# A change to a kernel

A Trainium2 kernel in raw Bass. Each change is traced through the code before it is run; then its result is given, and at the end why.

## The inputs

The reference program's inputs, by name, type and shape:

~~~text
x: float32 [1, 128, 256]
ctx_1024: float32 [1, 12544, 256]
mask_BxS2_ff1: float32 [1, 12544]
mask_BxSxS2_bk0: bool [1, 128, 12544]
L0_xattn_gamma_x: float32 [256]
L0_xattn_beta_x: float32 [256]
L0_xattn_gamma_l: float32 [256]
L0_xattn_beta_l: float32 [256]
L0_xattn_Wq: float32 [256, 512]
L0_xattn_Wkv: float32 [256, 1024]
L0_xattn_Wo: float32 [512, 256]
L0_attn_W_in: float32 [1024, 256]
L0_attn_conv_w: float32 [512, 1, 4]
L0_attn_conv_b: float32 [512]
L0_attn_A_log: float32 [512, 16]
L0_attn_D: float32 [512]
L0_attn_W_out: float32 [256, 512]
L0_ffn_shared_w1: float32 [256, 1024]
L0_ffn_shared_b1: float32 [1024]
L0_ffn_shared_w2: float32 [1024, 256]
L0_ffn_shared_b2: float32 [256]
L0_ffn_router_w: float32 [256, 8]
L0_ffn_router_b: float32 [8]
L0_ffn_exp_w1: float32 [8, 256, 1024]
L0_ffn_exp_b1: float32 [8, 1024]
L0_ffn_exp_w2: float32 [8, 1024, 256]
L0_ffn_exp_b2: float32 [8, 256]
L1_xattn_wq: float32 [256, 256]
L1_xattn_bq: float32 [256]
L1_xattn_wk: float32 [256, 256]
L1_xattn_bk: float32 [256]
L1_xattn_wv: float32 [256, 256]
L1_xattn_bv: float32 [256]
L1_attn_time_mix_k: float32 [1, 1, 256]
L1_attn_time_mix_v: float32 [1, 1, 256]
L1_attn_time_mix_r: float32 [1, 1, 256]
L1_attn_time_mix_g: float32 [1, 1, 256]
L1_attn_time_decay: float32 [16]
L1_attn_time_faaaa: float32 [16]
L1_attn_W_r: float32 [256, 256]
L1_attn_W_k: float32 [256, 256]
L1_attn_W_v: float32 [256, 256]
L1_attn_W_g: float32 [256, 256]
L1_attn_W_o: float32 [256, 256]
L1_attn_ln_w: float32 [256]
L1_attn_ln_b: float32 [256]
L1_ffn_W1: float32 [8, 256, 1024]
L1_ffn_b1: float32 [8, 1024]
L1_ffn_W2: float32 [8, 1024, 256]
L1_ffn_b2: float32 [8, 256]
L1_ffn_Wr: float32 [256, 8]
L1_ffn_br: float32 [8]
L2_xattn_ln_g: float32 [256]
L2_xattn_ln_b: float32 [256]
L2_xattn_w_in: float32 [1024, 256]
L2_xattn_wp_w1: float32 [128, 256]
L2_xattn_wp_b1: float32 [128]
L2_xattn_wp_ln_g: float32 [128]
L2_xattn_wp_ln_b: float32 [128]
L2_xattn_wp_w2: float32 [3, 128]
L2_xattn_wp_b2: float32 [3]
L2_xattn_w_out: float32 [256, 1024]
L2_xattn_b_out: float32 [256]
L2_attn_W_in: float32 [256, 1024]
L2_attn_W_conv: float32 [512, 1, 4]
L2_attn_b_conv: float32 [512]
L2_attn_W_xproj: float32 [512, 48]
L2_attn_W_dt: float32 [16, 512]
L2_attn_b_dt: float32 [512]
L2_attn_A_log: float32 [512, 16]
L2_attn_D: float32 [512]
L2_attn_W_out: float32 [512, 256]
L2_ffn_w1: float32 [256, 128]
L2_ffn_b1: float32 [128]
L2_ffn_w2: float32 [128, 8]
L2_ffn_b2: float32 [8]
L2_ffn_expert_W: float32 [8, 256, 256]
L2_ffn_expert_b: float32 [8, 256]
L3_attn_Wq: float32 [256, 256]
L3_attn_bq: float32 [256]
L3_attn_Wk: float32 [256, 256]
L3_attn_bk: float32 [256]
L3_attn_Wv: float32 [256, 256]
L3_attn_bv: float32 [256]
L3_ffn_W1: float32 [8, 256, 1024]
L3_ffn_b1: float32 [8, 1024]
L3_ffn_W2: float32 [8, 1024, 256]
L3_ffn_b2: float32 [8, 256]
~~~

## The kernel

This version passes the check below. Parts that the changes do not touch are left out, as marked.

~~~python
from contextlib import ExitStack
import numpy as np
import concourse.bass as bass
from concourse import mybir
P = 128
DIM = 256
DC = DIM // P
BANK = 512
EPS = 1e-5
ALU = mybir.AluOpType
ACT = mybir.ActivationFunctionType
AX = mybir.AxisListType
# ... lines 13 to 15 left out
MAX_CHUNK = 448
TILES = 7
# ... lines 18 to 29 left out
class Stage:
    def __init__(self, nc, name):
        self.nc, self.name = nc, name
        self.memory, self.sems, self.unstarted = ExitStack(), {}, []
# ... lines 34 to 36 left out
    def sb(self, name, shape, dt=F32):
        return self.memory.enter_context(self.nc.sbuf_tensor(f"{self.name}_{name}", shape, dt))
    def psum(self, name, banks=1):
        shape = [P, BANK] if banks == 1 else [P, banks, BANK]
        return self.memory.enter_context(self.nc.psum_tensor(f"{self.name}_{name}", shape, F32))
    def sem(self, name):
        if name not in self.sems:
            self.sems[name] = self.memory.enter_context(self.nc.semaphore(f"{self.name}_{name}"))
        return self.sems[name]
    def counted(self, name):
        if name not in self.sems:
            self.unstarted.append(self.sem(name))
        return self.sems[name]
# ... lines 50 to 59 left out
    S.unstarted = []
def after(eng, sem, n):
    eng.wait_ge(sem, n + 1)
class Link:
    def __init__(self, eng, sem):
        self.eng, self.sem, self.n = eng, sem, 0
# ... lines 66 to 69 left out
class Loads:
    def __init__(self, sem):
        self.sem, self.total = sem, 0
# ... lines 73 to 75 left out
def run_ahead(eng, steps, first, both, second, started=False):
# ... lines 77 to 83 left out
def norm_vector(dve, link, S, tag, x, xn, w, rows=P):
# ... lines 85 to 92 left out
def norm_scalar(act, S, tag, w, rows=P):
    act.wait_ge(S.sem(tag + "_var"), 1)
    act.activation(w[:rows, 9:10], w[:rows, 8:9], ACT.Sqrt).then_inc(S.sem(tag + "_std"), 1)
def turn_tensor(pe, S, tag, xn, ps, ident, ready=None):
    pe.wait_ge(S.sem(ready or tag + "_xn"), 1)
    for c in range(DC):
        last = pe.transpose(ps[:, c * P:(c + 1) * P], xn[:, c * P:(c + 1) * P], ident[:, :])
    last.then_inc(S.sem(tag + "_turned"), 1)
def turn_vector(dve, S, tag, xT, ps):
    dve.wait_ge(S.sem(tag + "_turned"), 1)
    dve.tensor_copy(xT[:, :, :], ps[:, 0:DIM].rearrange("p (c t) -> p c t", c=DC)).then_inc(
        S.sem(tag + "_xT"), 1)
    dve.wait_ge(S.sem(tag + "_xT"), 1)
def by_rows(w):
    return w.rearrange("(c p) n -> p c n", p=P)
def column(v):
    return v.rearrange("(c p) -> p c", p=P)
# ... lines 110 to 124 left out
    act.activation(probs, probs, ACT.Exp, accum_out=w[:, 1:2]).then_inc(S.sem(tag + "_exp"), 1)
class ExpertWeights:
    def __init__(self, nc, name, pairs, depth=4, small=()):
        self.S, self.pairs, self.depth = Stage(nc, name + "w"), pairs, depth
        self.small, self.loads = {}, Loads(self.S.sem("small"))
        for key, shape, parts in small:
            self.small[key] = (self.S.sb(key, shape), parts)
        self.w1 = [self.S.sb(f"w1_{k}", [P, DC, 1024]) for k in range(depth)]
        self.w2 = [self.S.sb(f"w2_{k}", [P, 8, DIM]) for k in range(depth)]
    def load(self, sp, e):
        S, k = self.S, e % self.depth
        first, second = self.pairs[e]
# ... lines 137 to 143 left out
        for buffer, parts in self.small.values():
# ... lines 145 to 158 left out
        S, k, last = self.S, e % self.depth, None
# ... lines 160 to 168 left out
        S, last = self.S, None
# ... lines 170 to 176 left out
        S, k, last = self.S, e % self.depth, None
# ... lines 178 to 185 left out
class AheadWeights:
    def __init__(self, nc, name, parts):
        self.S = Stage(nc, name)
        self.buffers = [(self.S.sb(key, shape), pieces) for key, shape, pieces in parts]
        self.loads = Loads(self.S.sem("loads"))
# ... lines 191 to 197 left out
        eng.wait_ge(self.S.sem("loads"), self.loads.total)
    def close(self):
        self.S.__exit__(None, None, None)
def l3_attn(nc, A, R):
    H, HD = 16, 16
    R.experts = ExpertWeights(nc, "l3f", [(A["L3_ffn_W1"][e], A["L3_ffn_W2"][e]) for e in range(8)], small=[
        ("b1r", [64, P], [(slice(0, 64), A["L3_ffn_b1"].rearrange("e (f p) -> (e f) p", p=P))]),
        ("b2", [8, DIM], [(slice(0, 8), A["L3_ffn_b2"])])])
    with Stage(nc, "l3a") as S:
        w, bias = R.ahead.tensors()
        xn, xT, nw = S.sb("xn", [P, DIM]), S.sb("xT", [P, DC, P]), S.sb("nw", [P, 16])
        qkv = S.sb("qkv", [P, 3 * DIM])
        qk, s, e, top = S.sb("qk", [P, DIM]), S.sb("s", [P, H]), S.sb("e", [P, H]), S.sb("top", [P, H])
        pt, pqk, pv = S.psum("pt"), S.psum("pqk"), S.psum("pv")
# ... lines 212 to 269 left out
        pt, pm = S.psum("pt"), S.psum("pm")
        ph = [S.psum(f"ph{b}", 2) for b in range(2)]
        py = [S.psum(f"py{b}") for b in range(2)]
# ... lines 273 to 340 left out
    X.S.__exit__(None, None, None)
    R.ahead.close()
# ... lines 343 to 355 stand in the diff
        self.rows = [sb(f"rows{k}", [P, P]) for k in range(2)]
        self.bank = mem.enter_context(nc.psum_tensor(f"{S.name}_stats_bank", [P, BANK], F32))
    def sem(self, n):
        return self.S.sem("stats_" + n)
    def load(self, sp, m):
# ... lines 361 to 382 stand in the diff
        act.activation(self.gap[:, at], self.spread[:, at], ACT.Sqrt).then_inc(self.sem("root"), 1)
    def reciprocal(self, dve, k):
        at = self.pieces[k]
        dve.wait_ge(self.sem("root"), k + 1)
        dve.reciprocal(self.R.rs[:, at], self.gap[:, at]).then_inc(self.sem("columns"), 1)
    def turn(self, pe, k):
        at = self.pieces[k]
        pe.wait_ge(self.sem("columns"), k + 1)
        pe.transpose(self.bank[0:at.stop - at.start, k * P:(k + 1) * P], self.R.rs[:, at], self.R.ident[:, :]).then_inc(
# ... lines 392 to 396 left out
    def store(self, sp, k):
        at = self.pieces[k]
# ... lines 399 to 411 stand in the diff
    HEADS = 4
    with ExitStack() as mem:
        def sb(name, shape, dt=F32):
            return mem.enter_context(nc.sbuf_tensor(f"{S.name}_max_{name}", shape, dt))
        def ps(name, banks=1):
# ... lines 417 to 425 stand in the diff
        kb = [sb(f"kb{b}", [P, 4, MAX_CHUNK], BF16) for b in range(2)]
        near = [sb(f"near{p}", [P, HEADS, MAX_CHUNK], BF16) for p in range(2)]
        running = [sb(f"running{p}", [P, HEADS, MAX_CHUNK], BF16) for p in range(2)]
# ... lines 429 to 431 left out
        sem = lambda n: S.counted("max_" + n)
        number = lambda b, i: 2 * i + b
# ... lines 434 to 455 stand in the diff
                        after(sp, sem(f"differences{p}"), number(b, i) + 1)
                        after(sp, sem(f"sums{p}"), number(b, i) + 1)
                    sp.sem_inc(S.sem("max_begun"), 1)
                    sp.dma_start(kt_dram[n].squeeze(0), kf[b][:, :, :]).then_inc(sem(f"spilled{b}"), 16)
# ... lines 460 to 469 stand in the diff
                    for b in range(2):
                        load_next(b, i)
# ... lines 472 to 474 left out
                chunks.load(sp, 0, 0)
# ... lines 476 to 485 left out
            def _(dve):
                dve.wait_ge(S.sem("max_started"), 3)
                def scale(b, i):
                    after(dve, sem(f"raw{b}"), (i + 1) * 32)
                    dve.tensor_tensor(xin[b][:, :, :], raw[b][:, :, :],
                                      rs[b][:, :].unsqueeze(1).broadcast_to([P, DC, MAX_CHUNK]), ALU.mult).then_inc(
                        sem(f"scaled{b}"), 1)
                def rotate(b, i, p):
                    n = 2 * number(b, i) + p
                    if p == 0:
                        after(dve, sem(f"cs{b}"), (i + 1) * 32)
                    after(dve, sem(f"differences{p}"), number(b, i))
                    after(dve, sem(f"sums{p}"), number(b, i))
# ... lines 499 to 519 left out
                def both(ahead, now, to_come=None):
# ... lines 521 to 539 left out
                for p in range(2):
                    after(dve, sem(f"folded{p}"), 2 * steps + 1 + p)
                    dve.tensor_reduce(top[:, HEADS * p:HEADS * (p + 1)], running[p][:, :, :], AX.X, ALU.max).then_inc(
                        S.sem("top"), 1)
                dve.wait_ge(S.sem("top"), 2)
                dve.tensor_tensor(top[:, :], top[:, :], seed[:, :], ALU.max).then_inc(S.sem("top"), 1)
                dve.wait_ge(S.sem("top"), 3)
            @block.scalar
            def _(act):
                def other_keys(b, i, c):
                    if c == 0:
                        after(act, sem(f"k1_spilled{b}"), i * 16)
                    after(act, sem("k1_proj"), DC * number(b, i) + c + 1)
                    act.activation(k1[b][:, c, :], p1[:, 0:MAX_CHUNK], ACT.Identity,
                                   bias=bias1[:, c:c + 1]).then_inc(sem("k1_read"), 1)
                def round_keys(b, i, p):
                    after(act, sem(f"scored{b}"), 2 * i)
                    after(act, sem(f"differences{p}"), number(b, i) + 1)
# ... lines 558 to 570 left out
                def both(ahead, now):
# ... lines 572 to 583 left out
            def _(pe):
# ... lines 585 to 615 left out
                def both(ahead, now):
# ... lines 617 to 661 left out
        g, ab, to = head_rows(n)
# ... lines 663 to 665 left out
        g, ab, to = head_rows(n)
# ... lines 667 to 672 left out
class QueryRows:
    def __init__(self, nc, S, mem, rows, qT, copies):
        self.S, self.rows, self.qT, self.copies = S, rows, qT, copies
        self.scratch = nc.dram_tensor(f"{S.name}_q_parts", (3 * DC, P, P), BF16, kind="Internal").ap()
        self.rest = mem.enter_context(nc.sbuf_tensor(f"{S.name}_q_rest", [P, DC * P], F32))
        self.parts = mem.enter_context(nc.sbuf_tensor(f"{S.name}_q_parts_sb", [P, 3, DC * P], BF16))
    def gpsimd(self, pool):
        link = Link(pool, self.S.sem("q_link"))
# ... lines 681 to 700 left out
class KeyChunks:
    def __init__(self, nc, S, A, R, mem, heads, kc, kt_src, v_src, project, masks):
        def sb(name, shape, dt=F32):
            return mem.enter_context(nc.sbuf_tensor(f"{S.name}_att_{name}", shape, dt))
        self.S, self.masks, self.wide = S, masks, heads == 8
        if self.wide:
            self.kt_src = kt_src.rearrange("(a p) (j g d) (n k) -> n a g d (p j) k", a=2, g=2, d=32, k=CHUNK)
        else:
            self.kt_src = kt_src.rearrange("c p (n k) -> n c p k", k=CHUNK)
        self.v_src = v_src.rearrange("c p (n k) -> n p c k", k=CHUNK) if project else v_src.rearrange(
            "(n t p) d -> n p t d", t=TILES, p=P)
        self.kt = [sb(f"kt{b}", [P, kc, CHUNK]) if self.wide else sb(f"kt{b}", [STACK + 3, 16, CHUNK], BF16)
                   for b in range(2)]
        self.kt_count = 16 * 4 if self.wide else 16 * len(PARTS_OF_K)
        self.vin = [sb(f"vin{b}", [P, DC, CHUNK] if project else [P, TILES, DIM]) for b in range(2)]
        if masks == "query_key":
            self.mq = [sb(f"mq{b}", [P, CHUNK], U8) for b in range(2)]
            self.mask_src = A["mask_qk"].rearrange("q (n k) -> n q k", k=CHUNK)
    def load(self, sp, b, i):
        sem = lambda n: self.S.counted("att_" + n)
# ... lines 721 to 728 left out
def attend(nc, S, R, heads, per_chunk, q, chunks, w_v, bias_v, top, masks, O, sums, last_tile=None, side=None):
# ... lines 730 to 734 left out
    mem = ExitStack()
    project = w_v is not None
    kt, vin, kt_count = chunks.kt, chunks.vin, chunks.kt_count
    with mem:
        def sb(name, shape, dt=F32):
            return mem.enter_context(nc.sbuf_tensor(f"{S.name}_att_{name}", shape, dt))
# ... lines 741 to 744 left out
        pt = [sb(f"pt{b}", [P, 8, P]) for b in range(2)]
        zl, zr = sb("zl", [P, P]), sb("zr", [P, BANK])
        first_exp = sb("first_exp", [P, 1])
        if project:
            rs = sb("rs", [P, 2 * TILES])
# ... lines 750 to 759 left out
        sem = lambda n: S.counted("att_" + n)
# ... lines 761 to 776 left out
        with nc.Block() as block:
# ... lines 778 to 803 left out
            def _(dve):
# ... lines 805 to 821 left out
                def subtract(i, t):
# ... lines 823 to 860 left out
                        dve.tensor_copy(rs[:, :], R.rs[:, bass.ds(i * per_body, per_body)]).then_inc(sem("rs"), 1)
                        after(dve, sem("rs"), i + 1)
# ... lines 863 to 1019 left out
class SplitKeys:
    def __init__(self, nc, S, A, R, mem, src=None, halves=False, spare=None):
        def sb(name, shape, dt=F32):
            return mem.enter_context(nc.sbuf_tensor(f"{S.name}_side_{name}", shape, dt))
        self.S, self.per_chunk = S, 2 if halves else 1
        if spare is None:
            self.xin, self.rest = sb("xin", [P, DC, CHUNK]), sb("rest", [P, DC, CHUNK])
            self.kp = [sb(f"kp{b}", [P, 3, DC, CHUNK], BF16) for b in range(self.per_chunk)]
        else:
            self.xin, self.rest, part = spare.room_for_splitting()
            self.kp = [part]
        self.kf = self.xin
        self.src = (A["ctxT"].rearrange("(c p) k -> c p k", p=P) if src is None else src).rearrange(
            "c p (n k) -> n p c k", k=CHUNK)
        self.dst = R.KS.rearrange("c p (n k) -> n p c k", k=CHUNK)
    def sem(self, n):
        return self.S.counted("side_" + n)
# ... lines 1037 to 1046 left out
    def parts(self, b):
# ... lines 1048 to 1069 left out
    def low_half(self, dve, i, b, c):
        after(dve, self.sem("middle"), 2 * (2 * i + b) + c + 1)
        parts = self.parts(b)
        dve.tensor_tensor(parts[:, 2, c, :], self.rest[:, c, :], parts[:, 1, c, :], ALU.subtract).then_inc(
            self.sem("low"), 1)
    def subtract(self, pool, i, b):
        m = 2 * i + b
        parts = self.parts(b)
# ... lines 1078 to 1087 left out
class FirstChunk:
    def __init__(self, sb):
        stack = sb("first_kt", [P, 16 * CHUNK], BF16)
        self.kt = stack[0:STACK + 3].rearrange("p (h k) -> p h k", h=16)
        self.stack = stack
        self.high = sb("first_high", [P, DC, CHUNK], BF16)
        self.vin, self.mrow = sb("first_vin", [P, DC * CHUNK]), sb("first_mrow", [P, CHUNK])
# ... lines 1095 to 1099 left out
class Heads16:
    def __init__(self, nc, S, A, R, masks):
        self.nc, self.S, self.A, self.R, self.keyed = nc, S, A, R, masks == "key"
        first = R.first
        self.high, self.kt = [first.high], [first.kt]
        if self.keyed:
            self.vin = [first.vin[:, :].rearrange("p (c k) -> p c k", c=DC)]
            self.mrow = [first.mrow]
            self.mask_src = R.mask_bias.rearrange("o (n k) -> n o k", k=CHUNK)
        else:
            self.vin = [first.vin[:, :].rearrange("p (t d) -> p t d", t=TILES)]
            self.mask_src = A["mask_qk"].rearrange("q (n k) -> n q k", k=CHUNK)
        self.high_src = R.KS[0:DC].rearrange("c p (n k) -> n p c k", k=CHUNK)
        self.stack_src = R.KS.rearrange("c p (n k) -> n c p k", k=CHUNK)
        self.v_src = A["ctxT"].rearrange("(c p) (n k) -> n p c k", p=P, k=CHUNK) if self.keyed else A["ctx"].rearrange(
            "(n t p) d -> n p t d", t=TILES, p=P)
    def allocate(self, mem, q_rows, proj):
        nc, S = self.nc, self.S
        def sb(name, shape, dt=F32):
            return mem.enter_context(nc.sbuf_tensor(f"{S.name}_{name}", shape, dt))
# ... lines 1120 to 1131 left out
    def sem(self, n):
        return self.S.counted("fl_" + n)
    def load_high(self, sp, i, b):
        src, sem = self.high_src[bass.ds(i * 2 + b, 1)].squeeze(0), self.sem(f"high{b}")
# ... lines 1136 to 1160 left out
    def run(self, lead, q, qb, qb_turned, O, bias):
        nc, S, R, keyed, sem, q_rows = self.nc, self.S, self.R, self.keyed, self.sem, self.q_rows
# ... lines 1163 to 1167 left out
        mem = ExitStack()
# ... lines 1169 to 1198 left out
        first = 2 if keyed else 1
# ... lines 1200 to 1205 left out
        with mem:
            def sb(name, shape, dt=F32):
                return mem.enter_context(nc.sbuf_tensor(f"{S.name}_{name}", shape, dt))
            v = [sb(f"v{b}", [P, TILES, H, 17]) for b in range(2)]
            pt = [sb(f"prob{u}", [P, 4, P]) for u in range(4)]
            junk = [sb(f"junk{n}", [P, 2, SPLIT], BF16) for n in range(2)]
            top = [sb(f"top{b}", [P, H]) for b in range(2)]
            gap, fac, F = sb("gap", [P, H]), sb("fac", [P, H, 32]), sb("F", [P, BANK])
            topT, parts = sb("topT", [H, P]), sb("top_parts", [H, 3, P], BF16)
# ... lines 1215 to 1221 left out
            with nc.Block() as block:
# ... lines 1223 to 1277 left out
                                after(dve, sem("gap"), m - 1)
# ... lines 1279 to 1287 left out
                        def link(ins):
                            nonlocal k
                            k += 1
                            ins.then_inc(sem("split_link"), 1)
                            after(dve, sem("split_link"), m * 5 + k)
# ... lines 1293 to 1322 left out
                                    sem("gap"), 1)
# ... lines 1324 to 1345 left out
                def _(act):
# ... lines 1347 to 1349 left out
                    def quad(i, b, n, at):
# ... lines 1351 to 1355 left out
                        if keyed:
                            act.sem_inc(S.sem("exps_begun"), 1)
                            ins = act.activation(into, scores, ACT.Exp,
                                                 bias=R.mask_col[:, bass.ds(m * TILES + n // 4, 1)])
# ... lines 1360 to 1380 left out
                                after(act, sem("gap"), m + 1)
# ... lines 1382 to 1544 left out
def l3_xattn(nc, A, R):
    H = 16
    R.ahead = AheadWeights(nc, "l3aw", [
        ("w", [P, DC, 3 * DIM], [((slice(None), slice(None), slice(n * DIM, (n + 1) * DIM)), by_rows(A[f"L3_attn_{name}"]))
                                 for n, name in enumerate(("Wq", "Wk", "Wv"))]),
        ("bias", [P, 3 * DIM], [((slice(None), slice(n * DIM, (n + 1) * DIM)), A[f"L3_attn_{name}"].partition_broadcast(P))
                                for n, name in enumerate(("bq", "bk", "bv"))])])
    with R.heads_last.S as S:
        xn, nw = S.sb("xn", [P, DIM]), S.sb("nw", [P, 16])
        qb = [S.sb(f"qb{c}", [P, 8, P], BF16) for c in range(DC)]
        qb_turned = [S.sb(f"qb_turned{c}", [P, 8, P], BF16) for c in range(DC)]
        hm = S.sb("hm", [P, 8])
        R.ident16 = S.sb("ident16", [P, P], BF16)
# ... lines 1558 to 1602 left out
def turned_queries(act, S, qb, qb_turned):
    act.wait_ge(S.sem("masked_q"), 2)
    act.activation(qb_turned[1][0:64, :, :], qb[1][64:P, :, :], ACT.Copy).then_inc(S.sem("queries_last"), 1)
    act.activation(qb_turned[1][64:P, :, :], qb[1][0:64, :, :], ACT.Copy).then_inc(S.sem("queries_last"), 1)
# ... lines 1607 to 1614 left out
def l1_xattn(nc, A, R):
    H = 16
    R.folded = FoldedKeys(nc, A, R.first.vin)
    R.early = DecayWeights(nc, A)
    with R.heads.S as S:
        xn, xT, nw = S.sb("xn", [P, DIM]), S.sb("xT", [P, DC, P]), S.sb("nw", [P, 16])
        qb = [S.sb(f"qb{c}", [P, 8, P], BF16) for c in range(DC)]
# ... lines 1622 to 1632 left out
        pt, pq, _ = heads.ring
        loads = Loads(S.sem("loads"))
        class Lead:
            def __init__(self):
                self.late = Loads(S.sem("late_loads"))
# ... lines 1638 to 1657 left out
            def vector(self, dve):
# ... lines 1659 to 1661 left out
                dve.wait_ge(S.sem("loads"), loads.total)
# ... lines 1663 to 1667 left out
                masked_queries(dve, S, qT, qb, qb_turned, hm)
            def tensor(self, pe):
                turn_tensor(pe, S, "n", xn, pt, R.ident)
                pe.wait_ge(S.sem("n_xT"), 1)
                pe.wait_ge(S.sem("loads"), loads.total)
# ... lines 1673 to 1677 left out
        heads.run(Lead(), q, qb, qb_turned, O, bv)
def l0_xattn(nc, A, R):
    H, HD, KC = 8, 64, 4
    INNER = H * HD
    R.ahead = AheadWeights(nc, "l0aw", [("w_in", [P, DC, 1024], [(slice(None), by_rows(A["L0_attn_W_in"]))])])
    with Stage(nc, "l0x") as S:
        q = S.sb("q", [P, KC, P])
        qb = S.sb("qb", [P, KC, P], BF16)
        top = S.sb("top", [P, H])
        wk, wv = S.sb("wk", [P, DC, INNER]), S.sb("wv", [P, DC, INNER])
        bias_k, bias_v = S.sb("bias_k", [P, KC]), S.sb("bias_v", [P, INNER])
        kl, vl = S.sb("kl", [P, KC, P]), S.sb("vl", [P, H, HD])
# ... lines 1690 to 1695 stand in the diff
            xn, nw, nw2 = sb("xn", [P, DIM]), sb("nw", [P, 16]), sb("nw2", [P, 16])
            ln, lT = sb("ln", [P, DIM]), sb("lT", [P, DC, P])
            wq = sb("wq", [P, DC, INNER])
            gl, bl = sb("gl", [P, DIM]), sb("bl", [P, DIM])
            gx, bx = sb("gx", [P, DC]), sb("bx", [P, DC])
            bxb = sb("bxb", [P, DC, P])
            pt, pq, pk, pv = [mem.enter_context(nc.psum_tensor(f"l0x_p{n}", [P, BANK], F32)) for n in range(4)]
            pbk, pbv = pt, pq
            pmk, pmv = [mem.enter_context(nc.psum_tensor(f"l0x_pm{n}", [P, BANK], F32)) for n in range(2)]
            gxb = sb("gxb", [P, DC, P])
            lscores = (pt, pq, pk, pv)
            keys = KeyStats(nc, S, A, R, mem)
            M = keys.M
            mask = sb("mask", [R.keys // P, P])
            with nc.Block() as block:
                @block.sync
                def _(sp):
                    keys.load(sp, 0)
# ... lines 1714 to 1716 left out
                    sp.dma_start(wk[:, :, :], by_rows(A["L0_xattn_Wk"])).then_inc(S.sem("wk"), 16)
                    keys.load(sp, 3)
                    sp.dma_start(wv[:, :, :], by_rows(A["L0_xattn_Wv"])).then_inc(S.sem("wv"), 16)
                    for m in range(keys.DEPTH, M):
                        keys.load(sp, m)
                        if m == 7:
                            sp.dma_start(mask[:, :], A["mask_row"]).then_inc(S.sem("masks"), 16)
                            sp.dma_start(R.mask_col[:, :], A["mask_turned"]).then_inc(S.sem("masks"), 16)
# ... lines 1725 to 1734 stand in the diff
                @block.scalar
                def _(act):
                    vectors = S.sem("vectors")
                    act.dma_start(gl[:, :], A["L0_xattn_gamma_l"].partition_broadcast(P)).then_inc(vectors, 16)
                    act.dma_start(bl[:, :], A["L0_xattn_beta_l"].partition_broadcast(P)).then_inc(vectors, 16)
                    norm_scalar(act, S, "n", nw)
                    act.dma_start(gx[:, :], column(A["L0_xattn_gamma_x"]), allow_slow_non_contiguous=True).then_inc(
                        vectors, 16)
                    norm_scalar(act, S, "m", nw2)
                    act.dma_start(bx[:, :], column(A["L0_xattn_beta_x"]), allow_slow_non_contiguous=True).then_inc(
                        vectors, 16)
                    act.wait_ge(S.sem("q_proj"), 1)
                    act.activation(qb[:, :, :], pq[:, :].rearrange("p (c t) -> p c t", c=KC), ACT.Copy, scale=HD ** -0.5)
                    heads_apart_scalar(act, q, pq, HD ** -0.5).then_inc(S.sem("q"), 1)
                    act.wait_ge(S.sem("latents_proj"), 1)
                    act.activation(klb[:, :, :], pk[:, :].rearrange("p (c t) -> p c t", c=KC), ACT.Copy)
                    heads_apart_scalar(act, kl, pk, 1.0)
                    act.activation(vl[:, :, :], pv[:, :].rearrange("p (h d) -> p h d", h=H), ACT.Copy).then_inc(
                        S.sem("latents"), 1)
# ... lines 1754 to 1761 stand in the diff
                    norm_vector(dve, link, S, "n", R.x[:, :], xn[:, :], nw)
                    norm_vector(dve, link, S, "m", xn[:, :], ln[:, :], nw2)
                    for m in range(M):
                        keys.stats(dve, m)
                        if m == 0:
                            dve.wait_ge(S.sem("vectors"), 64)
                            link(dve.tensor_tensor(ln[:, :], ln[:, :], gl[:, :], ALU.mult))
                            dve.tensor_tensor(ln[:, :], ln[:, :], bl[:, :], ALU.add).then_inc(S.sem("ln"), 1)
                            dve.tensor_copy(bxb[:, :, :], bx[:, :].unsqueeze(2).broadcast_to([P, DC, P])).then_inc(
                                S.sem("spread"), 1)
                            dve.tensor_scalar(gxb[:, :, :], gx[:, :].unsqueeze(2).broadcast_to([P, DC, P]), 1.0 / DIM, None,
                                              ALU.mult).then_inc(S.sem("spread"), 1)
                        if m == 1:
                            turn_vector(dve, S, "l", lT, pt)
                        if m == 6:
                            dve.wait_ge(S.sem("bias_proj"), 1)
                            dve.wait_ge(S.sem("means_proj"), 1)
                            for c in range(DC):
                                dve.scalar_tensor_tensor(wk[:, c, :], wk[:, c, :], gx[:, c:c + 1], pmk[:, :], ALU.mult,
                                                         ALU.subtract)
                                dve.scalar_tensor_tensor(wv[:, c, :], wv[:, c, :], gx[:, c:c + 1], pmv[:, :], ALU.mult,
                                                         ALU.subtract)
                        if m == 8:
                            dve.wait_ge(S.sem("latent_scores"), 1)
                            for hh in range(4):
                                dve.tensor_reduce(ltop[:, hh:H:4],
                                                  lscores[hh][:, 0:2 * P].rearrange("q (p k) -> q p k", p=2), AX.X,
                                                  ALU.max)
                        if m + 1 == keys.EARLY:
                            keys.variance(dve, key_link, 0)
                        if m == keys.EARLY:
                            keys.reciprocal(dve, 0)
                        if m == keys.EARLY + 1:
                            keys.copy(dve, 0)
                    keys.variance(dve, key_link, 1)
# ... lines 1797 to 1799 left out
                def _(pe):
# ... lines 1801 to 1808 left out
                    pe.wait_ge(S.sem("wk"), 16)
# ... lines 1810 to 1817 left out
                    pe.wait_ge(S.sem("spread"), 2)
# ... lines 1819 to 1823 left out
                    for o in range(KC):
                        for c in range(DC):
                            pe.matmul(pbk[:, o:o + 1], wk[:, c, o * P:(o + 1) * P], bx[:, c:c + 1],
# ... lines 1827 to 1832 left out
                    for p in range(2):
                        for ab in range(2):
                            for hh in range(4):
                                rows = slice(32 * hh, 32 * hh + 32)
                                last = pe.matmul(lscores[hh][:, p * P:(p + 1) * P], qb[rows, 2 * ab + p, :],
# ... lines 1838 to 1846 left out
                        link(pool.tensor_scalar(terms[:, :], terms[:, :], -1.0, 1.0, ALU.mult, ALU.add))
                        link(pool.tensor_scalar(terms[:, :], terms[:, :], -10000.0, None, ALU.mult))
                    pool.sem_inc(S.sem("mask_made"), 1)
# ... lines 1850 to 1856 stand in the diff
        with ExitStack() as mem:
            def sb(name, shape, dt=F32):
                return mem.enter_context(nc.sbuf_tensor(f"l0x_{name}", shape, dt))
# ... lines 1860 to 1865 left out
            with nc.Block() as block:
# ... lines 1867 to 1871 left out
                def _(dve):
                    link = Link(dve, S.sem("finish_link"))
                    dve.memset(ones[:, :], 1.0).then_inc(S.sem("ones"), 1)
                    dve.wait_ge(S.sem("totals"), 1)
                    for n in range(2):
                        link(dve.reciprocal(rec[:, 4 * n:4 * n + 4, :], pr[n][:, :].rearrange("p (h q) -> p h q", h=4)))
                    for g in range(2):
                        rows = slice(64 * g, 64 * g + 64)
# ... lines 1880 to 1886 left out
                def _(pe):
# ... lines 1888 to 1891 left out
                    last.then_inc(S.sem("totals"), 1)
# ... lines 1893 to 1905 left out
def l2_xattn(nc, A, R):
# ... lines 1907 to 1912 left out
    w, bias = folded.w, folded.bias
    with Stage(nc, "l2x") as S:
# ... lines 1915 to 1919 left out
        cs, dec, gT = S.sb("cs", [P, H]), S.sb("dec", [P, H]), S.sb("gT", [P, 2, H])
# ... lines 1921 to 1928 left out
        rows = S.sb("rows", [H, DIM])
        small, late = Loads(S.sem("small_loads")), Loads(S.sem("late_loads"))
        with ExitStack() as mem:
            def sb(name, shape, dt=F32):
                return mem.enter_context(nc.sbuf_tensor(f"l2x_{name}", shape, dt))
# ... lines 1934 to 1954 left out
            rs = sb("rs", [P, 2 * TILES])
# ... lines 1956 to 2031 left out
                        dve.tensor_copy(rs[:, :], R.rs[:, bass.ds(i * 2 * TILES, 2 * TILES)]).then_inc(S.counted("rs"), 1)
# ... lines 2033 to 2098 left out
                        S.sem("M"), 1)
# ... lines 2100 to 2184 left out
                            pe.wait_ge(folded.S.sem("first"), 16)
# ... lines 2186 to 2270 left out
                    pe.wait_ge(S.sem("M"), 1)
# ... lines 2272 to 2313 left out
INNER, STATES, TAPS = 512, 16, 4
# ... lines 2315 to 2317 left out
        last = dve.tensor_scalar(xc[:, c, :], pad[:, c, 0:P], taps[:, c, 0:1], None, ALU.mult)
# ... lines 2319 to 2325 left out
        last = dve.tensor_scalar(xc[:, c, :], xc[:, c, :], bias[:, c:c + 1], None, ALU.add)
# ... lines 2327 to 2342 left out
def mamba(nc, A, R, name, weights, selective, experts=None):
# ... lines 2344 to 2364 left out
        pt, pi, pg, po = S.psum("pt"), S.psum("pi"), S.psum("pg"), S.psum("po")
        pd, py = S.psum("pd"), S.psum("py")
        loads = Loads(S.sem("loads"))
# ... lines 2368 to 2396 left out
                dve.wait_ge(S.sem("loads"), loads.total)
# ... lines 2398 to 2464 left out
                act.wait_ge(S.sem("loads"), loads.total)
# ... lines 2466 to 2488 left out
                pe.wait_ge(S.sem("loads"), loads.total)
# ... lines 2490 to 2511 left out
    R.experts = ExpertWeights(nc, "l0f", [(A["L0_ffn_shared_w1"], A["L0_ffn_shared_w2"])] + [
        (A["L0_ffn_exp_w1"][e], A["L0_ffn_exp_w2"][e]) for e in range(8)], small=[
        ("b1r", [72, P], [(slice(0, 64), A["L0_ffn_exp_b1"].rearrange("e (f p) -> (e f) p", p=P)),
                          (slice(64, 72), A["L0_ffn_shared_b1"].rearrange("(f p) -> f p", p=P))]),
        ("b2", [8, DIM], [(slice(0, 8), A["L0_ffn_exp_b2"])]),
        ("b2s", [P, DIM], [(slice(0, P), A["L0_ffn_shared_b2"].partition_broadcast(P))]),
# ... lines 2518 to 2522 left out
    R.ahead = AheadWeights(nc, "l2aw", [("w_in", [P, DC, 1024], [(slice(None), by_rows(A["L2_attn_W_in"]))])])
# ... lines 2524 to 2527 left out
class DecayWeights:
    def __init__(self, nc, A):
        self.S, self.A, self.H = Stage(nc, "l1a"), A, 16
        S = self.S
        self.w = S.sb("w", [P, 5, DC, DIM])
        self.mixc, self.omm = S.sb("mixc", [P, 4, DC]), S.sb("omm", [P, 4, DC])
        self.td, self.u = S.sb("td", [P, self.H]), S.sb("u", [P, self.H])
        self.lnw, self.lnb = S.sb("lnw", [P, DIM]), S.sb("lnb", [P, DIM])
        self.lag, self.later, self.hm = S.sb("lag", [P, P]), S.sb("later", [P, P]), S.sb("hm", [P, 8])
        self.wm, self.att = S.sb("wm", [P, self.H, P]), S.sb("att", [P, self.H, P])
        self.decay_loads, self.loads = Loads(S.sem("decay_loads")), Loads(S.sem("loads"))
    def load_decays(self, sp):
        A, loads = self.A, self.decay_loads
# ... lines 2541 to 2545 left out
        A, loads = self.A, self.loads
# ... lines 2547 to 2555 left out
        S = self.S
# ... lines 2557 to 2563 left out
        S = self.S
# ... lines 2565 to 2567 left out
        S, H = self.S, self.H
# ... lines 2569 to 2806 left out
    def __init__(self, nc, A, room):
        self.S, self.A = Stage(nc, "l2w"), A
        self.mean, self.gb = room[:, 0:self.W], room[:, self.W:self.W + DIM].rearrange("p (c t) -> p c t", c=DC)
        S = self.S
        self.w = S.sb("w", [P, DC, self.W])
        self.g, self.b = S.sb("g", [P, DC]), S.sb("b", [P, DC])
        self.bias, self.bb = S.sb("bias", [P, self.W]), S.sb("bb", [P, DC, P])
        self.first = S.sb("first", [P, DC, CHUNK])
        self.loads = Loads(S.sem("loads"))
# ... lines 2816 to 3075 left out
        def sb(name, shape, dt=F32):
            return memory.enter_context(nc.sbuf_tensor(name, shape, dt))
# ... lines 3078 to 3136 left out
~~~

## The check

Each version is built for the chip and then run in the instruction-level simulator with its race detector on. The run must end, and the outputs must be finite and agree with the reference within bounds. A version can fail by a data race, a semaphore race, a deadlock, NaN or inf, wrong values, a read of memory that it has not written, or a refusal by the build. The simulator fills memory that was never written with NaN and refuses most reads of bytes that still belong to an earlier tile.

## Change 1, to the kernel above

~~~diff
--- before.py
+++ after.py
@@ -343,13 +343,18 @@
 class KeyStats:
     DEPTH = 4
     EARLY = 10
+    BY_SCALAR = 2
+    SCALAR_FROM = 5
     def __init__(self, nc, S, A, R, mem):
         def sb(name, shape, dt=F32):
             return mem.enter_context(nc.sbuf_tensor(f"{S.name}_stats_{name}", shape, dt))
+        self.total, self.minus = [sb(n, [P, R.keys // P]) for n in ("total", "minus")]
+        self.junk = [sb(f"junk{t}", [P, DIM]) for t in range(self.BY_SCALAR)]
         self.S, self.R, self.M = S, R, R.keys // CHUNK
         self.src = A["ctx"].rearrange("(n t p) d -> n p t d", t=TILES, p=P)
         n, early = R.keys // P, self.EARLY * TILES
         self.pieces = [slice(0, early), slice(early, n)]
+        self.parts = [((0, self.SCALAR_FROM), (self.SCALAR_FROM, self.EARLY)), ((self.EARLY, self.M),)]
         self.raw = [sb(f"raw{b}", [P, TILES, DIM]) for b in range(self.DEPTH)]
         self.st = sb("st", [P, n, 6])
         self.spread, self.gap = sb("spread", [P, n]), sb("gap", [P, n])
@@ -361,22 +366,51 @@
         b = m % self.DEPTH
         if m >= self.DEPTH:
             sp.wait_ge(self.sem("read"), m - self.DEPTH + 1)
+            if self.by_scalar(m - self.DEPTH):
+                sp.wait_ge(self.sem("squared"), m - self.DEPTH - self.SCALAR_FROM + 1)
         sp.dma_start(self.raw[b][:, :, :], self.src[m]).then_inc(self.sem(f"raw{b}"), 16)
     def stats(self, dve, m):
         b = m % self.DEPTH
         dve.wait_ge(self.sem(f"raw{b}"), 16 * (m // self.DEPTH + 1))
-        for t in range(TILES):
+        for t in range(self.by_scalar(m), TILES):
             last = dve.bn_stats(self.st[:, m * TILES + t, :], self.raw[b][:, t, :])
         last.then_inc(self.sem("read"), 1)
+    def by_scalar(self, m):
+        return self.BY_SCALAR if m >= self.SCALAR_FROM else 0
+    def squares_about_mean(self, act, m):
+        b, first = m % self.DEPTH, m * TILES
+        both = slice(first, first + self.BY_SCALAR)
+        act.wait_ge(self.sem(f"raw{b}"), 16 * (m // self.DEPTH + 1))
+        if m > self.SCALAR_FROM:
+            act.wait_ge(self.sem("squared"), m - self.SCALAR_FROM)
+        for t in range(self.BY_SCALAR):
+            last = act.activation(self.junk[t][:, :], self.raw[b][:, t, :], ACT.Identity,
+                                  accum_out=self.total[:, first + t:first + t + 1])
+        last.then_inc(self.sem("totals"), 1)
+        act.wait_ge(self.sem("totals"), m - self.SCALAR_FROM + 1)
+        act.activation(self.minus[:, both], self.total[:, both], ACT.Copy, scale=-1.0 / DIM).then_inc(self.sem("minus"), 1)
+        act.wait_ge(self.sem("minus"), m - self.SCALAR_FROM + 1)
+        for t in range(self.BY_SCALAR):
+            last = act.activation(self.junk[t][:, :], self.raw[b][:, t, :], ACT.Square,
+                                  bias=self.minus[:, first + t:first + t + 1],
+                                  accum_out=self.spread[:, first + t:first + t + 1])
+        last.then_inc(self.sem("squared"), 1)
     def variance(self, dve, link, k):
         at = self.pieces[k]
-        st, spread, gap = self.st[:, at, :], self.spread[:, at], self.gap[:, at]
-        dve.wait_ge(self.sem("read"), at.stop // TILES)
-        link(dve.tensor_tensor(gap, st[:, :, 1], st[:, :, 4], ALU.subtract))
-        link(dve.tensor_tensor(spread, st[:, :, 2], st[:, :, 5], ALU.add))
-        link(dve.tensor_tensor(gap, gap, gap, ALU.mult))
-        link(dve.scalar_tensor_tensor(spread, gap, DIM / 4, spread, ALU.mult, ALU.add))
-        dve.tensor_scalar(spread, spread, 1.0 / DIM, EPS, ALU.mult, ALU.add).then_inc(self.sem("variance"), 1)
+        last = at.stop // TILES
+        dve.wait_ge(self.sem("read"), last)
+        for first, stop in self.parts[k]:
+            view = lambda ap: ap[:, first * TILES:stop * TILES].rearrange(
+                "p (m t) -> p m t", t=TILES)[:, :, self.by_scalar(first):]
+            column = lambda n: view(self.st[:, :, n])
+            spread, gap = view(self.spread), view(self.gap)
+            link(dve.tensor_tensor(gap, column(1), column(4), ALU.subtract))
+            link(dve.tensor_tensor(spread, column(2), column(5), ALU.add))
+            link(dve.tensor_tensor(gap, gap, gap, ALU.mult))
+            link(dve.scalar_tensor_tensor(spread, gap, DIM / 4, spread, ALU.mult, ALU.add))
+        dve.wait_ge(self.sem("squared"), last - self.SCALAR_FROM)
+        dve.tensor_scalar(self.spread[:, at], self.spread[:, at], 1.0 / DIM, EPS, ALU.mult, ALU.add).then_inc(
+            self.sem("variance"), 1)
     def root(self, act, k):
         at = self.pieces[k]
         act.wait_ge(self.sem("variance"), k + 1)
@@ -399,13 +433,30 @@
         sp.wait_ge(self.sem("copied"), k + 1)
         sp.dma_start(self.R.rs_row.rearrange("o (t p) -> (o t) p", p=P)[at], self.rows[k][0:at.stop - at.start, :]).then_inc(
             self.sem(f"stored{k}"), 16)
-def rotated_keys(nc, S, A, R, qb, w_k, bias_k, other, top, chunks, seed):
+class KeyPassLoads:
+    def __init__(self, nc, S, A, R):
+        self.S = S
+        self.raw_src = A["ctxT"].rearrange("(c p) (n k) -> n p c k", p=P, k=MAX_CHUNK)
+        self.rs_src = R.rs_row.rearrange("o (n k) -> (o n) k", k=MAX_CHUNK)
+        self.turn_src = [A[n].rearrange("p (n k) -> n p k", k=MAX_CHUNK) for n in ("c_cos", "c_sin")]
+        self.raw = [S.sb(f"max_raw{b}", [P, DC, MAX_CHUNK]) for b in range(2)]
+        self.rs = [S.sb(f"max_rs{b}", [P, MAX_CHUNK]) for b in range(2)]
+        self.cs = [S.sb(f"max_cs{b}", [P, 2, MAX_CHUNK]) for b in range(2)]
+    def sem(self, n):
+        return self.S.counted("max_" + n)
+    def keys(self, sp, b, i):
+        sp.dma_start(self.raw[b][:, :, :], self.raw_src[bass.ds(2 * i + b, 1)].squeeze(0)).then_inc(self.sem(f"raw{b}"), 16)
+    def factors(self, sp, b, i):
+        sp.dma_start(self.rs[b][:, :], self.rs_src[bass.ds(2 * i + b, 1)].broadcast_to([P, MAX_CHUNK])).then_inc(
+            self.sem(f"raw{b}"), 16)
+    def turns(self, sp, b, i):
+        for n in range(2):
+            sp.dma_start(self.cs[b][:, n, :], self.turn_src[n][bass.ds(2 * i + b, 1)].squeeze(0)).then_inc(
+                self.sem(f"cs{b}"), 16)
+def rotated_keys(nc, S, A, R, qb, w_k, bias_k, other, top, chunks, seed, loads):
     nc = S.nc
     steps = R.keys // MAX_CHUNK // 2
-    rs_src = R.rs_row.rearrange("o (n k) -> (o n) k", k=MAX_CHUNK)
-    raw_src = A["ctxT"].rearrange("(c p) (n k) -> n p c k", p=P, k=MAX_CHUNK)
-    cos = A["c_cos"].rearrange("p (n k) -> n p k", k=MAX_CHUNK)
-    sin = A["c_sin"].rearrange("p (n k) -> n p k", k=MAX_CHUNK)
+    raw, rs, cs = loads.raw, loads.rs, loads.cs
     kt_dram = R.KT.rearrange("c p (n k) -> n p c k", k=MAX_CHUNK)
     k1_dram = R.K1.rearrange("c p (n k) -> n p c k", k=MAX_CHUNK)
     w1, bias1 = other
@@ -417,9 +468,6 @@
             shape = [P, BANK] if banks == 1 else [P, banks, BANK]
             return mem.enter_context(nc.psum_tensor(f"{S.name}_max_{name}", shape, F32))
         xin = [sb(f"xin{b}", [P, DC, MAX_CHUNK]) for b in range(2)]
-        raw = [sb(f"raw{b}", [P, DC, MAX_CHUNK]) for b in range(2)]
-        rs = [sb(f"rs{b}", [P, MAX_CHUNK]) for b in range(2)]
-        cs = [sb(f"cs{b}", [P, 2, MAX_CHUNK]) for b in range(2)]
         terms = [sb(f"terms{p}", [P, 4, MAX_CHUNK]) for p in range(2)]
         kf = [sb(f"kf{b}", [P, 4, MAX_CHUNK]) for b in range(2)]
         k1 = [sb(f"k1{b}", [P, DC, MAX_CHUNK]) for b in range(2)]
@@ -434,22 +482,15 @@
         with nc.Block() as block:
             @block.sync
             def _(sp):
-                def load_keys(b, i):
-                    n = bass.ds(number(b, i), 1)
-                    sp.dma_start(raw[b][:, :, :], raw_src[n].squeeze(0)).then_inc(sem(f"raw{b}"), 16)
-                    sp.dma_start(rs[b][:, :], rs_src[n].broadcast_to([P, MAX_CHUNK])).then_inc(sem(f"raw{b}"), 16)
-                def load_turns(b, i):
-                    n = bass.ds(number(b, i), 1)
-                    sp.dma_start(cs[b][:, 0, :], cos[n].squeeze(0)).then_inc(sem(f"cs{b}"), 16)
-                    sp.dma_start(cs[b][:, 1, :], sin[n].squeeze(0)).then_inc(sem(f"cs{b}"), 16)
                 def load_next(b, i):
                     after(sp, sem("k1_proj"), DC * number(b, i) + DC)
                     sp.sem_inc(S.sem("max_begun"), 1)
-                    load_keys(b, i + 1)
+                    loads.keys(sp, b, i + 1)
+                    loads.factors(sp, b, i + 1)
                     after(sp, sem("a_read"), 2 * number(b, i) + 2)
                     after(sp, sem("b_read"), 2 * number(b, i) + 2)
                     sp.sem_inc(S.sem("max_begun"), 1)
-                    load_turns(b, i + 1)
+                    loads.turns(sp, b, i + 1)
                 def spill(b, i):
                     n = bass.ds(number(b, i), 1)
                     for p in range(2):
@@ -460,10 +501,6 @@
                     after(sp, sem("k1_read"), DC * (number(b, i) + 1))
                     sp.sem_inc(S.sem("max_begun"), 1)
                     sp.dma_start(k1_dram[n].squeeze(0), k1[b][:, :, :]).then_inc(sem(f"k1_spilled{b}"), 16)
-                sp.wait_ge(S.sem("stats_stored0"), 16)
-                for b in range(2):
-                    load_keys(b, 0)
-                    load_turns(b, 0)
                 sp.wait_ge(S.sem("stats_stored1"), 16)
                 ahead = 2
                 with sp.Fori(0, steps - 1 - ahead) as i:
@@ -1690,6 +1727,7 @@
         klb = S.sb("klb", [P, KC, P], BF16)
         ltop = S.sb("ltop", [P, H])
         w1k, b1k = S.sb("w1k", [P, DC, DIM]), S.sb("b1k", [P, DC])
+        pass_loads = KeyPassLoads(nc, S, A, R)
         with ExitStack() as mem:
             def sb(name, shape, dt=F32):
                 return mem.enter_context(nc.sbuf_tensor(f"l0x_{name}", shape, dt))
@@ -1725,10 +1763,16 @@
                     sp.dma_start(w1k[:, :, :], by_rows(A["L1_xattn_wk"])).then_inc(S.sem("w1k"), 16)
                     sp.dma_start(b1k[:, :], column(A["L1_xattn_bk"]), allow_slow_non_contiguous=True).then_inc(
                         S.sem("w1k"), 16)
+                    for b in range(2):
+                        pass_loads.keys(sp, b, 0)
+                        pass_loads.turns(sp, b, 0)
                     keys.store(sp, 0)
                     sp.wait_ge(S.sem("mask_made"), 1)
                     sp.dma_start(R.mask_bias.rearrange("o (t p) -> (o t) p", p=P), mask[:, :]).then_inc(
                         S.sem("mask_out"), 16)
+                    sp.wait_ge(S.sem("stats_stored0"), 16)
+                    for b in range(2):
+                        pass_loads.factors(sp, b, 0)
                     sp.wait_ge(S.sem("mask_out"), 16)
                     sp.wait_ge(S.sem("w1k"), 32)
                     keys.store(sp, 1)
@@ -1754,8 +1798,11 @@
                     act.wait_ge(S.sem("bias_proj"), 1)
                     act.activation(bias_k[:, :], pbk[:, 0:KC], ACT.Copy)
                     act.activation(bias_v[:, :], pbv[:, :], ACT.Copy).then_inc(S.sem("banks_read"), 1)
-                    for k in range(2):
-                        keys.root(act, k)
+                    for m in range(keys.SCALAR_FROM, M):
+                        keys.squares_about_mean(act, m)
+                        if m == keys.EARLY:
+                            keys.root(act, 0)
+                    keys.root(act, 1)
                 @block.vector
                 def _(dve):
                     link, key_link = Link(dve, S.sem("dve_link")), Link(dve, S.sem("stats_link"))
@@ -1850,7 +1897,7 @@
         sums = S.sb("sums", [P, H, P])
         with ExitStack() as mem:
             chunks = KeyChunks(nc, S, A, R, mem, H, KC, R.KT, A["ctxT"].rearrange("(c p) k -> c p k", p=P), True, None)
-            rotated_keys(nc, S, A, R, qb, wk, bias_k, (w1k, b1k), top, chunks, ltop)
+            rotated_keys(nc, S, A, R, qb, wk, bias_k, (w1k, b1k), top, chunks, ltop, pass_loads)
             O = S.psum("O")
             side = SplitKeys(nc, S, A, R, mem, R.K1, halves=True)
             attend(nc, S, R, H, 2, q, chunks, wv, bias_v, top, None, O, sums, last_tile=(kl, vl), side=side)
~~~

### Trace

**Step 1. Hunks in order.**
- `KeyStats.__init__`: adds `total` and `minus` ([P, keys/128]), `junk` (two of [P, 256]), `parts`, and constants 2 and 5.
- `load`: adds a wait on `squared`. `stats`: starts at tile 2 once m >= 5. New `squares_about_mean` on ScalarE uses semaphores `totals`, `minus` and `squared`, and writes `spread`.
- `variance`: works per part on [p, m, t] views, waits on `squared`, then scales all of `spread[:, at]`.
- `KeyPassLoads`: takes over `raw`, `rs` and `cs` of the key pass, now owned by stage S.
- `rotated_keys`: drops those buffers and the first loads with their `stats_stored0` wait, and takes `loads`.
- `l0_xattn`: creates `pass_loads`; SP issues the first key and turn loads before `keys.store(sp, 0)`, and factors after `stats_stored0`; ScalarE runs m = 5..M-1 with `root(0)` at m = 10.

**Step 2. Can a chunk buffer be overwritten while ScalarE still reads it?** `load(m)` waits on `read` >= m-3 and, when `by_scalar(m - self.DEPTH)` is nonzero, on `squared` >= m-8.
- m = 8: the old chunk is 4, which ScalarE does not read; only `read` >= 5 is needed.
- m = 9: the old chunk is 5; `squared` >= 1, which is chunk 5's increment.
- - m = 13: the old chunk is 9; `squared` >= 5, which is chunk 9's.

The increment sits on the second Square, after both Identity passes, and the skill's PSUM page makes ScalarE's queue strict FIFO. The line `sp.wait_ge(self.sem("squared"), m - self.DEPTH - self.SCALAR_FROM + 1)` covers the reuse.

Both readers wait for `raw{b}` at 16*(m//4+1); for m = 5 that is 32, chunk 1 plus chunk 5. The next DMA on that semaphore cannot start before both readers have passed, so no two loads can mix in one count.

**Step 3. ScalarE's own dependencies.** The Trainium skill says a same-engine result used as the next operand can be read stale without a semaphore, so each link matters.
- m = 5: two Identity passes write `junk[0]`, `junk[1]` and `total` columns 35 and 36; `totals` becomes 1 and is waited for at 5-5+1 = 1.
- Copy scales both columns into `minus`, and `minus` >= 1 is waited for before Square takes it as bias.
- Square overwrites `junk`, after `totals`. At m = 6 the next Identity overwrites `junk` after `squared` >= 1.
- Last, m = M-1: `totals` and `minus` are awaited at M-5, after exactly M-5 increments.

Every operand is fp32 SBUF; bias is a [P, 1] column, which ScalarE accepts. The accumulator adds along the free dimension, giving the sum and then the sum of (x - mean)^2. The arithmetic is right.

**Step 4. Are unwritten bytes read in `variance`?** For m >= 5, `st` entries of tiles 0 and 1 are never written. Part (0, 5) starts its view at t = 0, part (5, 10) at t = 2, and (10, M) at t = 2. `column(n)` passes through the same view, so the missing entries are skipped.

`gap` is likewise unwritten at those columns, but `root` writes the whole `gap[:, at]` from `spread` before `reciprocal` reads it. `spread` at those columns comes from Square. For k = 0, `squared` >= 5 means chunks 5 to 9; for k = 1, M-5 means all of them. The final `tensor_scalar` follows that wait, and each earlier VectorE write goes through `link`.

The split tiles get M2a + M2b + (DIM/4)*gap^2 and the ScalarE tiles get their sum of squares; both are then divided by DIM with EPS added once.

**Step 5. Could VectorE and ScalarE collide in `spread` or `gap`?** At m = 9 VectorE may begin the link operations before `squared` reaches 5. VectorE then writes columns 37..41, 44..48 and so on, while ScalarE writes 35, 36, 42, 43 and so on. The named elements are disjoint. During `variance(0)`'s last operation over columns 0..69, ScalarE can be on chunk 10, columns 70 and 71. `root(0)` writes `gap` 0..69 after `variance` >= 1, while VectorE later uses columns from 70. No shared byte remains unordered.

**Step 6. Is there a wait cycle around m = 10?** VectorE runs `variance(0)` after stats of 9 and needs `squared` 5. ScalarE supplies that before chunk 10. ScalarE's chunk 10 needs only load 10, which needs `read` >= 7 and `squared` >= 2. Then `root(0)` needs `variance` 1. VectorE's `reciprocal(0)` at m = 10 waits for that root, which now stands after chunk 10's squares. ScalarE never needs VectorE's chunk 10 for it.

Earlier, load 9 needs `squared` 1, and ScalarE reaches its loop only after `bias_proj`. The visible inputs of that projection are `wk`, issued before the load loop, and `spread`, `bx` and the turned latents, produced at m = 0 and 1. VectorE's wait at m = 6 is likewise satisfiable without load 9. The middle of the PE program is left out.

At the tail, SP waits for `stats_stored0` after issuing store 0 and before store 1; `copied` 2 does not depend on SP. No cycle is visible.

**Step 7. Do the moved loads keep their order and counts?** Keys and turns read input tensors only. Factors b = 0, 1 read row keys 0..895, seven tiles, all inside the first 70 that store 0 writes. The line `sp.wait_ge(S.sem("stats_stored0"), 16)` now sits in the first block, ahead of those DMAs on the same SP program. Later chunks still follow `stats_stored1`.

`raw0` gets 16 + 16 and `cs0` gets 16 + 16, as `after(..., (i+1) * 32)` expects, plus the starting 1. The names match, `max_raw0` and so on, on the same S.

These semaphores are now first met by `counted` in the earlier block. They go into `unstarted`, from which they leave only where `S.unstarted = []` stands; the starting lines are left out. `max_started` >= 3 still precedes VectorE's consumption, and the wait of 33 needs all three contributions in any order.

**Step 8. Buffer lifetime and space.** `pass_loads` belongs to S and outlives both blocks, so DMAs crossing the block boundary land in live memory. The later WAR waits, `k1_proj`, `a_read` and `b_read`, are unchanged.

Growth is 7168 + 3584 + 7168 = 17,920 bytes in the statistics and attention phases, plus 2,048 for `junk` and the two small columns in the first. The key pass itself does not grow. The total cannot be formed from the printed lines, so space stays an open risk.

**Step 9. Weighing.** No printed line gives a race, an unwritten read or a cycle. The riskiest new access is ScalarE's second reader of `raw`, closed by the `squared` wait in `load`; next is the early factor load, closed by the moved `stats_stored0` wait. The remaining doubt is SBUF in the attention phase and the hidden start of the counted semaphores. The forecast is a pass.

Verdict before the run: it passes the check (chance of passing: 80 in 100).

### Result

The version failed with a data race.

~~~text
RaceCondition: Single-core race (core 0)
WRITE(l0x_max_xin0) without proper synchronization with prior op READ(l0x_stats_rows1) that updates l0x_stats_stored1 to 16, but this WRITE only waited on l0x_stats_stored1 >= 0. The prior op is SDMA packets on HWDGE queue of SP (qSPDynamicHW) engines 0,1,2,3,4,5,6,7,8,9,10,11,12,13 (#35 on engine 0).
Prior Instruction I-132 :  SP DMACopy wait:S[l0x_stats_copied]>=2 out=[dt.float32@scratch_rs_set+8960:[[128, 28], [1, 128]]] in=[dt.float32@l0x_stats_rows1_set:[[128, 28], [1, 128]]] queue=qSPDynamicHW mode=Copy oob_is_err=True cce_op=AluOpType.bypass single_packet=False ant_dge_precooked=True  update:S[l0x_stats_stored1]+=16
Current Instruction I-714 : DVE TensorTensor wait:S[l0x_max_raw0]>=33 out=[dt.float32@l0x_max_xin0_set:[[896, 128], [1, 896]]] in=[dt.float32@l0x_max_raw0_set:[[896, 128], [1, 896]], dt.float32@l0x_max_rs0_set:[[448, 128], [0, 2], [1, 448]]] op=AluOpType.mult  update:S[l0x_max_scaled0]++1
  F
~~~

## Trying a fix

The prior operation, I-132, is `keys.store(sp, 1)`: it reads `rows1` and raises `stats_stored1` to 16. The current one, I-714, is VectorE's first `scale`, which writes `xin0` over those bytes after only `raw0` >= 33. That 33 is the start's 1 plus 16 from `pass_loads.keys` and 16 from `pass_loads.factors`. The change moved both calls before store 1. Formerly both loads followed that store on SP's queue, so their writes followed its reads in each shared ring; now neither does. SP's `stats_stored1` wait holds back only SP. VectorE therefore needs a wait of its own before its first write. It also covers `mask` and `rows0`, since SP issues store 1 after waiting for `mask_out` and `stats_stored0`. Reordering would give up the early loads.

~~~diff
--- before.py
+++ after.py
@@ -523,4 +523,5 @@
             def _(dve):
                 dve.wait_ge(S.sem("max_started"), 3)
+                dve.wait_ge(S.sem("stats_stored1"), 16)
                 def scale(b, i):
                     after(dve, sem(f"raw{b}"), (i + 1) * 32)
~~~

Store 1 was issued in the previous block and adds exactly 16, so the wait can be met without VectorE and adds no cycle, count or byte. It precedes every `scale`, and writes fed by `xin` follow. The remaining risk is a key-pass write by another engine that depends only on `raw`, such as ScalarE's `k1`; that buffer lies well past `xin` and likely past the statistics buffers. A second fault hidden behind this one is possible in later phases. Chance of passing: 82 in 100.

The patched version passed the check.

The run confirms that VectorE's added `stats_stored1` wait removes the reported race and adds no deadlock; the patched version was not run on a chip. It cures the fault, giving up any overlap of the first `scale` with store 1. "Reordering would give up the early loads" is too broad: moving only the `pass_loads.factors` calls below `keys.store(sp, 1)` keeps keys and turns early, and the wait for 33 still cannot pass without a load that follows the store; that order was not run. The `k1` dependence was a guess at left-out lines.

## Why change 1 failed

The Trainium skill's DMA page gives the rule: within one engine's queue, a later descriptor's completion shows that an earlier one has finished reading; across engines nothing is ordered. By its way of choosing engines, the 28-row store uses the lowest 14 and a 128-partition load all 16, so the loads formerly had packets behind the store's in each of its rings, and their completion vouched for its reads.

A chip could be harmed: nothing orders the write with the read, so scaled keys could be stored into `rs_row`. Not run.

The trace in hindsight. Step 8 is incomplete: "DMAs crossing the block boundary land in live memory" is true of the destinations of the moved loads, but the step did not look at the source of store 1, which can also cross the boundary while `rows1` is freed.

Step 7 asked whether the moved loads "keep their order", but checked only data dependences and counts. It did not ask what their completion used to prove. The printed diff shows both the old place of the loads, after the first block, and the new one above `keys.store(sp, 1)`. The `rows` and `xin` allocations from two successive `ExitStack`s are printed too. Step 9's "No printed line gives a race" falls with this.

Steps 2 to 6 hold against the printed lines; the patched version leaves that ScalarE work unchanged and passes.

To carry over. When loads are moved ahead of another DMA on the same queue, check whether a wait on their semaphore also proved that this DMA had finished reading a source buffer whose memory is freed and reused afterwards.
